# A change to a kernel

A Trainium2 kernel in Tile for eight cores. Each change is traced through the code before it is run; then its result is given, and at the end why.

## The inputs

From the reference program:

~~~python
kernel_name = 'mk_sandwich_d2_jaxref_r4_a6207f'
~~~

The reference program's inputs, by name, type and shape, before any split over the cores:

~~~text
L0_attn_x: bfloat16 [2, 1024, 512]
L0_attn_Wq: bfloat16 [512, 512]
L0_attn_bq: bfloat16 [512]
L0_attn_Wkv: bfloat16 [512, 128]
L0_attn_bkv: bfloat16 [128]
L0_ffn_w1: bfloat16 [1408, 512]
L0_ffn_w2: bfloat16 [1408, 512]
L0_ffn_w3: bfloat16 [512, 1408]
L1_attn_q_w: bfloat16 [512, 512]
L1_attn_kv_w: bfloat16 [256, 512]
L1_attn_c_w: bfloat16 [512, 512]
L1_ffn_w_gate: bfloat16 [512, 2048]
L1_ffn_w_up: bfloat16 [512, 2048]
L1_ffn_w_down: bfloat16 [2048, 512]
~~~

## The kernel

This version passes the check below.

~~~python
import numpy as np
import ml_dtypes
from concourse import mybir
import concourse.bass as bass
BF = mybir.dt.bfloat16
F32 = mybir.dt.float32
I32 = mybir.dt.int32
ACT = mybir.ActivationFunctionType
ALU = mybir.AluOpType
AX = mybir.AxisListType
ALL8 = ("core_a", "core_b", "hbm")
GROUPS = [list(range(8))]
D = 512
NH0 = 1408
HS = NH0 // 8
NI = 2048
EPS = 1e-5
PIECES = ((0, 2), (2, 6), (6, 11))
def input_shard_spec():
    return {
        "L0_ffn_w1": (ALL8, None),
        "L0_ffn_w2": (ALL8, None),
        "L0_ffn_w3": (None, ALL8),
    }
def _tables():
    inv = 1.0 / (10000.0 ** (2.0 * np.arange(16, dtype=np.float32) / 32.0))
    rope = np.zeros((8, 128, 2, 256), np.float32)
    offs = np.zeros((8, 16), np.int32)
    msk = np.zeros((8, 128, 40), np.float32)
    d = np.arange(128) % 32 // 2
    for c in range(8):
        b, j = c // 4, c % 4
        pos = np.concatenate([np.arange(128) + 128 * j, np.arange(128) + 128 * (7 - j)]).astype(np.float32)
        ang = pos[None, :] * inv[d][:, None].astype(np.float32)
        rope[c, :, 0] = np.cos(ang)
        rope[c, :, 1] = np.sin(ang)
        for t in range(3):
            if j > t:
                core, half, qo = 4 * b + t, 0, 0
            else:
                core, half, qo = 4 * b + 3 - t + j, 1, 128
            offs[c, t] = core * 512 + half * 256
            offs[c, 8 + t] = qo
            msk[c, :, t] = 1.0 if j > t else 0.0
            msk[c, :, 4 + t] = 0.0 if j > t else 1.0
        offs[c, 12] = 4 * b
        for a in range(2):
            own = (j, 7 - j)[a]
            for i in range(8):
                kb = (i % 4, 7 - i % 4)[i // 4]
                msk[c, :, 8 + 16 * a + 2 * i] = 1.0 if kb < own else 0.0
                msk[c, :, 9 + 16 * a + 2 * i] = 1.0 if kb == own else 0.0
    ident = np.eye(128, dtype=np.float32)
    tri = (np.arange(128)[:, None] <= np.arange(128)[None, :]).astype(np.float32)
    i = np.arange(32)
    sel = np.broadcast_to((i[None, None, :] % 4 == np.arange(4)[None, :, None]), (128, 4, 32)).reshape(128, 128)
    p = np.arange(128)
    spread = np.stack([(p[:, None] // 32 == p[None, :] // 32) & (p[:, None] % 32 == r) for r in range(4)], 1).reshape(128, 512)
    bf = ml_dtypes.bfloat16
    cst = np.concatenate([ident, tri, sel.astype(np.float32), spread.astype(np.float32), tri.T, (p[:, None] // 32 == np.arange(4)[None, :]).astype(np.float32)], 1)
    return rope.reshape(8, 128, 512).astype(bf), offs, msk, cst.astype(bf)
def kernel(tc, ins, outs):
    nc = tc.nc
    x, out = ins["L0_attn_x"], outs[0]
    rope_np, offs_np, msk_np, cst_np = _tables()
    rope_d = nc.inline_tensor(rope_np, name="ropetab")
    offs_d = nc.inline_tensor(offs_np, name="offstab")
    msk_d = nc.inline_tensor(msk_np, name="msktab")
    cst_d = nc.inline_tensor(cst_np, name="csttab")
    def after(inst, prereq):
        tc.add_manual_dep(inst.ins, prereq.ins.name,
                          mybir.DependencyInfo(mybir.DependencyClass.Sync, mybir.DependencyReason.DATA), reason="order")
    with tc.sbuf_pool(name="sb", bufs=1) as sb, tc.sbuf_pool(name="wk", bufs=2) as wk, \
         tc.psum_pool(name="pbig", bufs=2) as pbig, tc.psum_pool(name="pacc", bufs=2) as pacc:
        turn = [0]
        def acc(shape, dt=F32):
            turn[0] ^= 1
            return pacc.tile(shape, dt, name="acc" if turn[0] else "bcc")
        nc.scalar.preload_act_table_set("natural_log_exp_and_others")
        kvg = sb.tile([128, 8, 512], BF, name="kvg")
        ofull = [sb.tile([128, 8, D], BF, name=f"ofull{t}") for t in range(2)]
        gnorm = sb.tile([1, 8, 1], F32, name="gnorm")
        f0_cm = tc.sbuf_pool(name="f0", bufs=1)
        f0 = f0_cm.__enter__()
        e0_cm = tc.sbuf_pool(name="e0", bufs=1, side="right")
        e0 = e0_cm.__enter__()
        gall = f0.tile([8, 4], F32, name="gall")
        w12g = [f0.tile([128, 8, 8, 16 * (j1 - j0)], BF, name=f"w12g{i}") for i, (j0, j1) in enumerate(PIECES)]
        w3ga = f0.tile([128, 8, D], BF, name="w3ga")
        w3gb = f0.tile([128, 3, D], BF, name="w3gb")
        def bcast(cc, i, dst, src, pat, full, **sizes):
            inc = cc.remote_dma_broadcast_einops(dst, src, remote_sem=cc.sems[i], repeat=pat, sizes=sizes or None)
            cc.wait_inc(cc.sems[i], inc, acquire=[full])
        with tc.collective(replica_groups=GROUPS, shared_outs=[t[:] for t in (gall, *w12g, w3ga, w3gb)], sems=6) as cc:
            w1s = e0.tile([88, 2, D], BF, name="w1s")
            w2s = e0.tile([88, 2, D], BF, name="w2s")
            w3s = e0.tile([128, 4, HS], BF, name="w3s")
            nc.sync.dma_start(out=w1s[:], in_=ins["L0_ffn_w1"].rearrange("(s p) d -> p s d", p=88))
            nc.sync.dma_start(out=w2s[:], in_=ins["L0_ffn_w2"].rearrange("(s p) d -> p s d", p=88))
            nc.sync.dma_start(out=w3s[:], in_=ins["L0_ffn_w3"].rearrange("(o p) h -> p o h", p=128))
            pid = nc.sync.partition_id()
            b_ = pid // 4
            j_ = pid % 4
            xa = sb.tile([128, 2, D], BF, name="xa")
            nc.sync.dma_start(out=xa[:, 0, :], in_=x[bass.ds(b_, 1), bass.ds(j_ * 128, 128), :].rearrange("a p d -> (a p) d"))
            nc.sync.dma_start(out=xa[:, 1, :], in_=x[bass.ds(b_, 1), bass.ds(896 - j_ * 128, 128), :].rearrange("a p d -> (a p) d"))
            cst = sb.tile([128, 1028], BF, name="cst")
            nc.sync.dma_start(out=cst[:], in_=cst_d[:, :])
            ident, tri, sel, spread, low, grp = cst[:, 0:128], cst[:, 128:256], cst[:, 256:384], cst[:, 384:896], cst[:, 896:1024], cst[:, 1024:1028]
            wkv = sb.tile([128, 4, 128], BF, name="wkv")
            nc.sync.dma_start(out=wkv[:], in_=ins["L0_attn_Wkv"].rearrange("(k p) c -> p k c", p=128))
            bkv = sb.tile([1, 128], BF, name="bkv")
            nc.sync.dma_start(out=bkv[:], in_=ins["L0_attn_bkv"][:].unsqueeze(0))
            ones_f = sb.tile([128, 128], F32, name="ones_f")
            nc.vector.memset(ones_f[:], 1.0)
            ones_b = sb.tile([128, 128], BF, name="ones_b")
            nc.vector.memset(ones_b[:], 1.0)
            nhalf = sb.tile([128, 1], F32, name="nhalf")
            nc.vector.memset(nhalf[:], -0.5)
            epst = sb.tile([128, 1], F32, name="epst")
            nc.vector.memset(epst[:], EPS)
            wu_ps = pbig.tile([128, 2, 512], F32, name="big")
            warm = sb.tile([128, 512], BF, name="warm")
            nc.vector.memset(warm[:], 0.0)
            for _ in range(8):
                nc.tensor.matmul(wu_ps[:, 0], lhsT=warm[:, 0:128], rhs=warm[:], start=True, stop=True)
            last = {}
            def switch_tables(name):
                last["table"] = nc.scalar.preload_act_table_set(name)
                after(last["table"], last["act"])
            def ln_coef(src, eps=EPS, on_act=False):
                st = wk.tile([128, 6], F32, name="st", bufs=4)
                mv = wk.tile([128, 2], F32, name="mv", bufs=8)
                ve = wk.tile([128, 1], F32, name="ve", bufs=4)
                rs = wk.tile([128, 1], F32, name="rs", bufs=8)
                nc.vector.bn_stats(st[:], src)
                nc.vector.bn_aggr(mv[:], st[:])
                if on_act:
                    nc.scalar.activation(out=ve[:], in_=mv[:, 1:2], func=ACT.Ln, bias=epst[:], scale=1.0)
                    last["act"] = nc.scalar.activation(out=rs[:], in_=ve[:], func=ACT.Exp, scale=-0.5)
                else:
                    nc.vector.tensor_scalar(out=ve[:], in0=mv[:, 1:2], scalar1=eps, scalar2=None, op0=ALU.add)
                    nc.gpsimd.tensor_tensor(out=rs[:], in0=ve[:], in1=nhalf[:], op=ALU.pow)
                return mv[:, 0:1], rs[:]
            def norm(dst, src, coef):
                nc.vector.tensor_scalar(out=dst, in0=src, scalar1=coef[0], scalar2=coef[1], op0=ALU.subtract, op1=ALU.mult)
            def transpose_to(dst, src, eng="v", nm=None):
                pt = pacc.tile([128, 4, 128], BF, name=nm) if nm else acc([128, 4, 128], BF)
                for k in range(4):
                    nc.tensor.transpose(out=pt[:, k, :], in_=src[:, k * 128:(k + 1) * 128], identity=ident)
                if eng == "v":
                    nc.vector.tensor_copy(dst, pt[:])
                else:
                    nc.scalar.copy(out=dst, in_=pt[:])
            def add_ln(y, xprev, xnew, eps, on_act=True):
                m, rs = ln_coef(y, eps)
                xs = wk.tile([128, D], F32, name="xs")
                nc.vector.scalar_tensor_tensor(out=xs[:], in0=y, scalar=rs, in1=xprev, op0=ALU.mult, op1=ALU.add)
                xn = wk.tile([128, D], BF, name="xn")
                norm(xn[:], xs[:], ln_coef(xs[:]))
                c = wk.tile([128, 1], F32, name="c")
                nc.vector.scalar_tensor_tensor(out=c[:], in0=m, scalar=-1.0, in1=rs, op0=ALU.mult, op1=ALU.mult)
                if on_act:
                    nc.scalar.activation(out=xnew, in_=xs[:], func=ACT.Identity, bias=c[:], scale=1.0)
                else:
                    nc.vector.tensor_scalar(out=xnew, in0=xs[:], scalar1=c[:], scalar2=None, op0=ALU.add)
                return xn
            ps = sb.tile([128, 3], F32, name="ps")
            nc.vector.memset(ps[:], 0.0)
            junk = e0.tile([128, 2, D], BF, name="junk")
            nc.scalar.activation(out=junk[0:88], in_=w1s[:], func=ACT.Abs, accum_out=ps[0:88, 0:1])
            nc.vector.tensor_reduce(out=ps[0:88, 1:2], in_=w2s[:], axis=AX.XY, op=ALU.add, apply_absolute_value=True)
            nc.scalar.activation(out=junk[:].rearrange("p a b -> p (a b)")[:, 0:4 * HS], in_=w3s[:].rearrange("p o h -> p (o h)"), func=ACT.Abs, accum_out=ps[:, 2:3])
            gp = acc([1, 4])
            nc.tensor.matmul(gp[:, 0:3], lhsT=ones_f[:, 0:1], rhs=ps[:], start=True, stop=True)
            gs = sb.tile([1, 4], F32, name="gs")
            nc.scalar.copy(out=gs[:, 0:3], in_=gp[:, 0:3])
            bcast(cc, 0, gall[:, 0:3], gs[:, 0:3], "R p f -> S (R p) f", gall[:])
            scale_sent = cc.last_trigger
            qws = f0.tile([128, 4, D], BF, name="qws")
            after(nc.sync.dma_start(out=qws[:], in_=ins["L1_attn_q_w"].rearrange("(o p) d -> p o d", p=128)), scale_sent)
            kvws = f0.tile([128, 2, D], BF, name="kvws")
            after(nc.sync.dma_start(out=kvws[:], in_=ins["L1_attn_kv_w"].rearrange("(o p) d -> p o d", p=128)), scale_sent)
            msk = sb.tile([128, 40], F32, name="msk")
            after(nc.sync.dma_start(out=msk[:], in_=msk_d[bass.ds(pid, 1), :, :].rearrange("a p f -> (a p) f")), scale_sent)
            rope = sb.tile([128, 2, 256], BF, name="rope")
            after(nc.sync.dma_start(out=rope[:], in_=rope_d[bass.ds(pid, 1), :, :].rearrange("a p (s f) -> (a p) s f", s=2)), scale_sent)
            x1 = sb.tile([128, 2, D], F32, name="x1")
            xn1T = sb.tile([128, 4, 256], BF, name="xn1T")
            wv = wkv[:].rearrange("p k (g two d) -> p k g two d", g=4, two=2)
            bv = bkv[:].rearrange("o (g two d) -> o g two d", g=4, two=2)
            xns = [wk.tile([128, D], BF, name="xn") for t in range(2)]
            for t in range(2):
                norm(xns[t][:], xa[:, t, :], ln_coef(xa[:, t, :], on_act=True))
            w12r = e0.tile([128, 2, 4, HS], BF, name="w12r")
            pw = pbig.tile([128, 2, 512], F32, name="big")
            pwv = pw[:].bitcast(BF)
            for wi, ws in ((0, w1s), (1, w2s)):
                for k in range(4):
                    for s in range(2):
                        nc.tensor.transpose(out=pwv[:, wi, k * HS + s * 88:k * HS + (s + 1) * 88], in_=ws[:, s, k * 128:(k + 1) * 128], identity=ident[0:88, 0:88])
                nc.scalar.copy(out=w12r[:, wi].rearrange("p k h -> p (k h)"), in_=pwv[:, wi, 0:4 * HS])
            thp = pw[:, 0, 500:504]
            nc.tensor.matmul(thp[:, 0:3], lhsT=ones_f[0:8, :], rhs=gall[:, 0:3], start=True, stop=True)
            th = sb.tile([128, 3], F32, name="th")
            nth = sb.tile([128, 3], F32, name="nth")
            n_el = float(NH0 * D)
            nc.vector.tensor_scalar(out=th[:], in0=thp[:, 0:3], scalar1=0.5 / n_el, scalar2=0.5e-8, op0=ALU.mult, op1=ALU.add)
            nc.vector.tensor_scalar(out=nth[:], in0=thp[:, 0:3], scalar1=-0.5 / n_el, scalar2=-0.5e-8, op0=ALU.mult, op1=ALU.add)
            vps = []
            for t in range(2):
                xnT = wk.tile([128, 4, 128], BF, name="xnT")
                transpose_to(xnT[:], xns[t][:])
                vp = acc([128, 64])
                for k in range(4):
                    nc.tensor.matmul(vp[:], lhsT=xnT[:, k, :], rhs=wv[:, k, :, 1, :], start=(k == 0), stop=False)
                nc.tensor.matmul(vp[:], lhsT=ones_b[0:1, :], rhs=bv[:, :, 1, :], start=False, stop=True)
                vps.append(vp)
            w3ra = e0.tile([128, D], BF, name="w3ra")
            w3rb = e0.tile([48, D], BF, name="w3rb")
            pw = pbig.tile([128, 2, 512], F32, name="big")
            pwv = pw[:].bitcast(BF)
            for o in range(4):
                nc.tensor.transpose(out=pwv[:, 0, o * 128:(o + 1) * 128], in_=w3s[:, o, 0:128], identity=ident)
                nc.tensor.transpose(out=pwv[0:48, 1, o * 128:(o + 1) * 128], in_=w3s[:, o, 128:HS], identity=ident)
            nc.scalar.copy(out=w3ra[:], in_=pwv[:, 0, 0:512])
            nc.scalar.copy(out=w3rb[:], in_=pwv[0:48, 1, 0:512])
            def ternary(dst, src, wi, tmp):
                p = src.shape[0]
                nc.vector.tensor_scalar(out=tmp, in0=src, scalar1=nth[0:p, wi:wi + 1], scalar2=None, op0=ALU.is_lt)
                nc.vector.tensor_scalar(out=dst, in0=src, scalar1=th[0:p, wi:wi + 1], scalar2=None, op0=ALU.is_gt)
                nc.vector.tensor_tensor(out=dst, in0=dst, in1=tmp, op=ALU.subtract)
            for i, (j0, j1) in list(enumerate(PIECES))[0:2]:
                n = 16 * (j1 - j0)
                q = e0.tile([128, 2, 4, n], BF, name=f"w12q{i}")
                tmp = e0.tile([128, 2, 4, n], BF, name=f"w12t{i}")
                for wi in range(2):
                    ternary(q[:, wi], w12r[:, wi, :, j0 * 16:j1 * 16], wi, tmp[:, wi])
                bcast(cc, 1 + i, w12g[i][:].rearrange("p r w f -> p r (w f)"), q[:].rearrange("p w k f -> p (w k f)"), "R p f -> S p R f", w12g[i][:])
            filler = acc([128, 512])
            for _ in range(18):
                nc.tensor.matmul(filler[:], lhsT=warm[:, 0:128], rhs=warm[:], start=True, stop=True)
            for t in range(2):
                vn = wk.tile([128, 4, 1, 16], F32, name="vn")
                norm(vn[:].rearrange("p g o d -> p (g o d)"), vps[t][:], ln_coef(vps[t][:], on_act=True))
                nc.vector.tensor_tensor(out=x1[:, t, :].rearrange("p (g h d) -> p g h d", g=4, h=8),
                                        in0=xa[:, t, :].rearrange("p (g h d) -> p g h d", g=4, h=8),
                                        in1=vn[:].to_broadcast([128, 4, 8, 16]), op=ALU.add)
            for t in range(2):
                xn = wk.tile([128, D], BF, name="xn")
                m, rs = ln_coef(x1[:, t, :], on_act=True)
                nb = wk.tile([128, 1], F32, name="nb")
                nc.vector.scalar_tensor_tensor(out=nb[:], in0=m, scalar=-1.0, in1=rs, op0=ALU.mult, op1=ALU.mult)
                last["act"] = nc.scalar.activation(out=xn[:], in_=x1[:, t, :], func=ACT.Identity, bias=nb[:], scale=rs)
                transpose_to(xn1T[:, :, t * 128:(t + 1) * 128], xn[:], "s")
                if t == 0:
                    filler = acc([128, 4, 128])
                    for _ in range(12):
                        nc.tensor.matmul(filler[:], lhsT=warm[:, 0:128], rhs=xn1T[:, :, 0:128], start=True, stop=True)
            for i, (j0, j1) in list(enumerate(PIECES))[2:]:
                n = 16 * (j1 - j0)
                q = e0.tile([128, 2, 4, n], BF, name=f"w12q{i}")
                tmp = e0.tile([128, 2, 4, n], BF, name=f"w12t{i}")
                for wi in range(2):
                    ternary(q[:, wi], w12r[:, wi, :, j0 * 16:j1 * 16], wi, tmp[:, wi])
                bcast(cc, 1 + i, w12g[i][:].rearrange("p r w f -> p r (w f)"), q[:].rearrange("p w k f -> p (w k f)"), "R p f -> S p R f", w12g[i][:])
            w3qa = e0.tile([128, D], BF, name="w3qa")
            w3qb = e0.tile([48, D], BF, name="w3qb")
            w3ta = e0.tile([128, D], BF, name="w3ta")
            w3tb = e0.tile([48, D], BF, name="w3tb")
            ternary(w3qa[:], w3ra[:], 2, w3ta[:])
            ternary(w3qb[:], w3rb[:], 2, w3tb[:])
            bcast(cc, 4, w3ga[:], w3qa[:], "R (j q) o -> S (R q) j o", w3ga[:], j=8, q=16)
            bcast(cc, 5, w3gb[:], w3qb[:], "R (j q) o -> S (R q) j o", w3gb[:], j=3, q=16)
            w3_sent = cc.last_trigger
        with tc.collective(replica_groups=GROUPS, shared_outs=[t[:] for t in (kvg, gnorm, *ofull)], sems=4) as cc:
            qwT = sb.tile([128, 4, D], BF, name="qwT")
            qwR = sb.tile([128, 4, D], BF, name="qwR")
            kvT = sb.tile([128, 4, 256], BF, name="kvT")
            kwR = sb.tile([128, 4, 128], BF, name="kwR")
            cwT = sb.tile([128, 4, D], BF, name="cwT")
            def rotated(dst, src):
                d2 = dst.rearrange("p k (c two) -> p k c two", two=2)
                s2 = src.rearrange("p k (c two) -> p k c two", two=2)
                nc.scalar.mul(out=d2[:, :, :, 0], in_=s2[:, :, :, 1], mul=-1.0)
                nc.scalar.copy(out=d2[:, :, :, 1], in_=s2[:, :, :, 0])
            def prep_kv(k):
                pt = acc([128, 2, 128], BF)
                for o in range(2):
                    nc.tensor.transpose(out=pt[:, o, :], in_=kvws[:, o, k * 128:(k + 1) * 128], identity=ident)
                nc.scalar.copy(out=kvT[:, k, :], in_=pt[:].rearrange("p o c -> p (o c)"))
            def prep_q(k):
                pt = acc([128, 4, 128], BF)
                for o in range(4):
                    nc.tensor.transpose(out=pt[:, o, :], in_=qws[:, o, k * 128:(k + 1) * 128], identity=ident)
                nc.scalar.copy(out=qwT[:, k, :].rearrange("p (r g d) -> p g r d", g=4, r=4), in_=pt[:].rearrange("p g (r d) -> p g r d", r=4))
            prep = [lambda k=k: (prep_kv(k), prep_q(k)) for k in range(4)]
            e0_cm.__exit__(None, None, None)
            f1_cm = tc.sbuf_pool(name="f1", bufs=1, side="right", reuse_waits="tile")
            f1 = f1_cm.__enter__()
            offs = sb.tile([1, 16], I32, name="offs")
            after(nc.sync.dma_start(out=offs[:], in_=offs_d[bass.ds(pid, 1), :]), w3_sent)
            cws = f0.tile([128, 4, D], BF, name="cws")
            after(nc.sync.dma_start(out=cws[:], in_=ins["L1_attn_c_w"].rearrange("(o p) d -> p o d", p=128)), w3_sent)
            wg = f1.tile([128, 4, NI], BF, name="wg")
            wu = f1.tile([128, 4, NI], BF, name="wu")
            wd = f1.tile([128, 4, 4, D], BF, name="wd")
            for k in range(4):
                after(nc.sync.dma_start(out=wg[:, k], in_=ins["L1_ffn_w_gate"][k * 128:(k + 1) * 128, :]), w3_sent)
                after(nc.sync.dma_start(out=wu[:, k], in_=ins["L1_ffn_w_up"][k * 128:(k + 1) * 128, :]), w3_sent)
            switch_tables("exp_and_others")
            hd = f0.tile([128, 11, 256], BF, name="hd")
            jpairs = [(0, 1), (2, 3), (4, 5), (6, 7), (8, 9), (10,)]
            def gather(js):
                i = next(i for i, p in enumerate(PIECES) if p[0] <= js[0] < p[1])
                res = []
                for j in js:
                    jj = j - PIECES[i][0]
                    wj = f0.tile([128, 8, 8, 16], BF, name="wj", bufs=5)
                    nc.vector.tensor_copy(wj[:].rearrange("p w r q -> p r w q"), w12g[i][:, :, :, jj * 16:(jj + 1) * 16])
                    res.append(wj)
                return res
            def hidden(js, wjs):
                pgu = pbig.tile([128, 2, 2, 256], F32, name="big")
                for jn in range(len(js)):
                    for wi in range(2):
                        for k in range(4):
                            nc.tensor.matmul(pgu[:, jn, wi, :], lhsT=wjs[jn][:, wi * 4 + k].rearrange("p r q -> p (r q)"), rhs=xn1T[:, k, :], start=(k == 0), stop=(k == 3))
                return pgu
            with tc.manual_schedule(engines={mybir.EngineType.PE, mybir.EngineType.Activation, mybir.EngineType.DVE}):
                wjs = [gather(jpairs[0]), gather(jpairs[1])]
                pgu = hidden(jpairs[0], wjs.pop(0))
                for n, js in enumerate(jpairs):
                    m = len(js)
                    sg = f0.tile([128, 2, 256], F32, name="sg", bufs=2)
                    after(nc.scalar.activation(out=sg[:, 0:m], in_=pgu[:, 0:m, 0, :], func=ACT.Tanh, scale=0.5), last["table"])
                    if n + 1 < len(jpairs):
                        nxt = hidden(jpairs[n + 1], wjs.pop(0))
                    if prep:
                        prep.pop(0)()
                    if n + 2 < len(jpairs):
                        wjs.append(gather(jpairs[n + 2]))
                    nc.vector.scalar_tensor_tensor(out=hd[:, js[0]:js[0] + m, :], in0=sg[:, 0:m], scalar=1.0, in1=pgu[:, 0:m, 1, :], op0=ALU.add, op1=ALU.mult)
                    pgu = nxt
                o0 = []
                for t in range(2):
                    o = acc([128, D])
                    for j in range(11):
                        w3 = w3ga[:, j, :] if j < 8 else w3gb[:, j - 8, :]
                        nc.tensor.matmul(o[:], lhsT=hd[:, j, t * 128:(t + 1) * 128], rhs=w3, start=(j == 0), stop=(j == 10))
                    o0.append(o)
                idle = acc([128, 512])
                for _ in range(14):
                    nc.tensor.matmul(idle[:], lhsT=warm[:, 0:128], rhs=warm[:], start=True, stop=True)
            rotated(kwR[:], kvT[:, :, 0:128])
            rotated(qwR[:], qwT[:])
            cwp = f0.tile([128, 4, 4, 128], BF, name="cwp")
            for o in range(4):
                nc.scalar.copy(out=cwp[:, o].rearrange("p r (g d) -> p g r d", g=4), in_=cws[:, o, :].rearrange("p (g r d) -> p g r d", g=4, r=4))
            for r in range(4):
                pt = acc([128, 4, 128], BF)
                for o in range(4):
                    nc.tensor.transpose(out=pt[:, o, :], in_=cwp[:, o, r, :], identity=ident)
                nc.scalar.copy(out=cwT[:, r, :], in_=pt[:].rearrange("p o c -> p (o c)"))
            x2 = sb.tile([128, 2, D], F32, name="x2")
            xn2T = sb.tile([128, 4, 256], BF, name="xn2T")
            kvo = sb.tile([128, 512], BF, name="kvo")
            qT = sb.tile([128, 4, 256], BF, name="qT")
            for t in range(2):
                xn = add_ln(o0[t][:], x1[:, t, :], x2[:, t, :], 4 * EPS)
                transpose_to(xn2T[:, :, t * 128:(t + 1) * 128], xn[:], "s")
                tk = slice(t * 128, (t + 1) * 128)
                pk = acc([128, 3, 128])
                for i, w in ((0, kvT), (1, kwR)):
                    for k in range(4):
                        nc.tensor.matmul(pk[:, i, :], lhsT=w[:, k, 0:128], rhs=xn2T[:, k, tk], start=(k == 0), stop=(k == 3))
                for k in range(4):
                    nc.tensor.matmul(pk[:, 2, :], lhsT=xn2T[:, k, tk], rhs=kvT[:, k, 128:256], start=(k == 0), stop=(k == 3))
                kt1 = wk.tile([128, 128], F32, name="kt1")
                kt2 = wk.tile([128, 128], F32, name="kt2")
                nc.vector.tensor_tensor(out=kt1[:], in0=pk[:, 0, :], in1=rope[:, 0, tk], op=ALU.mult)
                nc.vector.tensor_tensor(out=kt2[:], in0=pk[:, 1, :], in1=rope[:, 1, tk], op=ALU.mult)
                nc.vector.tensor_tensor(out=kvo[:, t * 256:t * 256 + 128], in0=kt1[:], in1=kt2[:], op=ALU.add)
                nc.scalar.copy(out=kvo[:, t * 256 + 128:t * 256 + 256], in_=pk[:, 2, :])
            bcast(cc, 0, kvg[:], kvo[:], "R p f -> S p R f", kvg[:])
            kv_sent = cc.last_trigger
            f0_cm.__exit__(None, None, None)
            f2_cm = tc.sbuf_pool(name="f2", bufs=1, reuse_waits="tile")
            f2 = f2_cm.__enter__()
            scale = 1.0 / float(np.sqrt(32.0))
            limit = (60.0 / scale) ** 2
            gk_own = sb.tile([1, 1], F32, name="gkown")
            gq = sb.tile([1, 1], F32, name="gq")
            def exp_scale(q2, k2, name):
                ok = sb.tile([1, 1], F32, name=name + "k")
                nc.vector.tensor_scalar(out=ok[:], in0=q2, scalar1=k2, scalar2=limit, op0=ALU.mult, op1=ALU.is_le)
                ps_ = acc([128, 1])
                nc.tensor.matmul(ps_[:], lhsT=ones_f[0:1, :], rhs=ok[:], start=True, stop=True)
                fs = sb.tile([128, 1], F32, name=name + "s")
                nc.vector.tensor_scalar(out=fs[:], in0=ps_[:], scalar1=scale, scalar2=None, op0=ALU.mult)
                return fs, ps_
            def square_sums(nrm, src, n):
                sq = f2.tile([128, 4, 128], BF, name="sq", bufs=2)
                nc.scalar.activation(out=sq[:, 0:n], in_=src, func=ACT.Square)
                for i in range(n):
                    nc.tensor.matmul(nrm[:, i, :], lhsT=sq[:, i, :], rhs=grp, start=True, stop=True)
            def largest(dst, nrm):
                mx = wk.tile([128, 1], BF, name="nmx")
                nc.vector.tensor_reduce(out=mx[:], in_=nrm, axis=AX.XY, op=ALU.max)
                row = acc([1, 128])
                nc.tensor.matmul(row[:], lhsT=mx[:], rhs=ident, start=True, stop=True)
                nc.vector.tensor_reduce(out=dst, in_=row[:], axis=AX.X, op=ALU.max)
            knrm = acc([128, 2, 4])
            square_sums(knrm[:], kvo[:].rearrange("p (t f) -> p t f", t=2)[:, :, 0:128], 2)
            largest(gk_own[:], knrm[:])
            bcast(cc, 3, gnorm[:], gk_own[:], "R p f -> S p R f", gnorm[:])
            norm_sent = cc.last_trigger
            qnrm = [acc([128, 4, 4]) for _ in range(2)]
            for t in range(2):
                tk = slice(t * 128, (t + 1) * 128)
                pq = pbig.tile([128, 2, 4, 128], F32, name="big")
                for i, w in ((0, qwT), (1, qwR)):
                    for r in range(4):
                        for k in range(4):
                            nc.tensor.matmul(pq[:, i, r, :], lhsT=w[:, k, r * 128:(r + 1) * 128], rhs=xn2T[:, k, tk], start=(k == 0), stop=(k == 3))
                qt1 = wk.tile([128, 4, 128], BF, name="qt1")
                qt2 = wk.tile([128, 4, 128], BF, name="qt2")
                nc.vector.tensor_tensor(out=qt1[:], in0=pq[:, 0], in1=rope[:, 0, tk].unsqueeze(1).to_broadcast([128, 4, 128]), op=ALU.mult)
                nc.vector.tensor_tensor(out=qt2[:], in0=pq[:, 1], in1=rope[:, 1, tk].unsqueeze(1).to_broadcast([128, 4, 128]), op=ALU.mult)
                nc.vector.tensor_tensor(out=qT[:, :, tk], in0=qt1[:], in1=qt2[:], op=ALU.add)
                square_sums(qnrm[t][:], qT[:, :, tk], 4)
            for k in range(4):
                after(nc.sync.dma_start(out=wd[:, k], in_=ins["L1_ffn_w_down"][k * 512:(k + 1) * 512, :].rearrange("(p r) h -> p r h", r=4)), norm_sent)
            gk = sb.tile([1, 1], F32, name="gk")
            nc.vector.tensor_reduce(out=gk[:], in_=gnorm[:].rearrange("p r f -> p (r f)"), axis=AX.X, op=ALU.max)
            gqt = sb.tile([1, 2], F32, name="gqt")
            for t in range(2):
                largest(gqt[:, t:t + 1], qnrm[t][:])
            nc.vector.tensor_tensor(out=gq[:], in0=gqt[:, 0:1], in1=gqt[:, 1:2], op=ALU.max)
            fs_all, ok_ps = exp_scale(gq[:], gk[:], "all")
            okb = sb.tile([128, 1], F32, name="okb")
            nc.vector.tensor_copy(okb[:], ok_ps[:])
            flag = sb.tile([1, 1], I32, name="flag")
            nc.vector.tensor_scalar(out=flag[:], in0=gq[:], scalar1=gk[:], scalar2=limit, op0=ALU.mult, op1=ALU.is_gt)
            vals = {}
            for i, hi_ in [(t, 4096 - 256) for t in range(3)] + [(8 + t, 128) for t in range(3)] + [(12, 4)]:
                vals[i] = nc.gpsimd.value_load(offs[0:1, i:i + 1], min_val=0, max_val=hi_)
            Z, O = [None, None], [None, None]
            slots, n_acc, tot = [], {0: 0, 1: 0}, {}
            qA, qB = qT[:, :, 0:128], qT[:, :, 128:256]
            probs = {}
            def scores(n):
                kb, qb, diag, _ = slots[n]
                P = f2.tile([128, 4, 4, 128], BF, name="P", bufs=4)
                for half in range(2):
                    sp = pbig.tile([128, 2, 4, 128], F32, name="big")
                    for gi in range(2):
                        g = 2 * half + gi
                        nc.tensor.matmul(sp[:, gi], lhsT=kb[32 * g:32 * g + 32, :], rhs=qb[32 * g:32 * g + 32], start=True, stop=True, tile_position=(32 * g, 0))
                    last["act"] = nc.scalar.activation(out=P[:, 2 * half:2 * half + 2], in_=sp[:], func=ACT.Exp, scale=fs_all[:])
                if diag:
                    nc.vector.tensor_tensor(out=P[:].rearrange("p g r q -> p (g r) q"), in0=P[:].rearrange("p g r q -> p (g r) q"),
                                            in1=tri.unsqueeze(1).to_broadcast([128, 16, 128]), op=ALU.mult)
                probs[n] = P
            def weigh(n):
                P = probs.pop(n)
                for a, vblk, sblk in slots[n][3]:
                    st, sp_ = n_acc[a] == 0, n_acc[a] == tot[a] - 1
                    n_acc[a] += 1
                    for g in range(4):
                        nc.tensor.matmul(O[a][32 * g:32 * g + 32], lhsT=vblk[:, 32 * g:32 * g + 32], rhs=P[:, g], start=st, stop=sp_, tile_position=(0, 32 * g))
                    for r in range(4):
                        for g in range(4):
                            nc.tensor.matmul(Z[a][32 * g:32 * g + 32], lhsT=sblk[:, 32 * r:32 * r + 32], rhs=P[:, g, r, :], start=st and r == 0, stop=sp_ and r == 3, tile_position=(0, 32 * g))
            oT = sb.tile([128, 2, 4, 128], BF, name="oT")
            oS = f2.tile([128, 2, 4, 128], BF, name="oS")
            nc.gpsimd.memset(oS[:], 0.0)
            x3 = sb.tile([128, 2, D], F32, name="x3")
            xn3T = sb.tile([128, 2, 4, 128], BF, name="xn3T")
            def finish_attention(a):
                rz = wk.tile([128, 128], BF, name="rz")
                with nc.allow_low_precision(reason="1 / Z is a bf16 matmul operand"):
                    nc.vector.reciprocal(rz[:], Z[a][:])
                rb = pacc.tile([128, 4, 128], F32, name=("acc", "bcc")[a])
                for r in range(4):
                    nc.tensor.matmul(rb[:, r, :], lhsT=spread[:, r * 128:(r + 1) * 128], rhs=rz[:], start=True, stop=True)
                rbs = wk.tile([128, 4, 128], F32, name="rbs")
                nc.scalar.mul(out=rbs[:], in_=rb[:], mul=okb[:])
                nc.vector.tensor_tensor(out=oT[:, a], in0=O[a][:], in1=rbs[:], op=ALU.mult)
                nc.vector.tensor_tensor(out=oT[:, a], in0=oT[:, a], in1=oS[:, a], op=ALU.add)
            def safe_attention():
                kst = f2.tile([128, 4, 256], BF, name="hsA")
                nc.gpsimd.tensor_copy(kst[:], kvg[:, bass.ds(vals[12], 4), 0:256])
                kst2 = f2.tile([128, 4, 256], BF, name="kst")
                nc.gpsimd.tensor_copy(kst2[:], kvg[:, bass.ds(vals[12], 4), 256:512])
                bias = f2.tile([128, 2, 8, 128], BF, name="hsB")
                for a in range(2):
                    for i in range(8):
                        c0 = 8 + 16 * a + 2 * i
                        nc.vector.tensor_scalar(out=bias[:, a, i, :], in0=low, scalar1=msk[:, c0 + 1:c0 + 2], scalar2=msk[:, c0:c0 + 1], op0=ALU.mult, op1=ALU.add)
                nc.vector.tensor_scalar(out=bias[:], in0=bias[:], scalar1=1.0, scalar2=1e30, op0=ALU.subtract, op1=ALU.mult)
                oq = f2.tile([128, 8, 128], BF, name="d", bufs=2)
                bf_, of_ = bias[:].rearrange("p a i k -> p (a i k)"), oq[:].rearrange("p n c -> p (n c)")
                qf_ = qT[:].rearrange("p r t -> p (r t)")
                blocks = [(kst, kst2)[i // 4][:, i % 4] for i in range(8)]
                with tc.For_i(0, 2, 1) as a, tc.For_i(0, 4, 1) as r:
                    at = r * 256 + a * 128
                    qc = f2.tile([128, 128], BF, name="qc")
                    nc.vector.tensor_copy(qc[:], qf_[:, bass.ds(at, 128)])
                    bc = f2.tile([128, 8, 128], BF, name="sgl", bufs=2)
                    nc.vector.tensor_copy(bc[:].rearrange("p i k -> p (i k)"), bf_[:, bass.ds(a * 1024, 1024)])
                    oc = f2.tile([128, 128], BF, name="oc")
                    for g in range(4):
                        gs_ = slice(32 * g, 32 * g + 32)
                        sp = pbig.tile([128, 2, 4, 128], F32, name="big")
                        for i, kk in ((0, kst), (1, kst2)):
                            nc.tensor.matmul(sp[:, i], lhsT=qc[gs_, :], rhs=kk[gs_, :, 0:128], start=True, stop=True, tile_position=(32 * g, 0))
                        sm = [f2.tile([128, 4, 128], F32, name="h", bufs=3) for _ in range(2)]
                        mx = wk.tile([128, 4], F32, name="mx")
                        for i in range(2):
                            nc.vector.tensor_tensor(out=sm[i][:], in0=sp[:, i], in1=bc[:, 4 * i:4 * i + 4, :], op=ALU.add)
                            nc.vector.tensor_reduce(out=mx[:, i:i + 1], in_=sm[i][:], axis=AX.XY, op=ALU.max)
                        nc.vector.tensor_tensor(out=mx[:, 2:3], in0=mx[:, 0:1], in1=mx[:, 1:2], op=ALU.max)
                        nc.vector.tensor_scalar(out=mx[:, 3:4], in0=mx[:, 2:3], scalar1=-scale, scalar2=None, op0=ALU.mult)
                        pr = f2.tile([128, 8, 128], BF, name="ab", bufs=2)
                        zz = wk.tile([128, 4], F32, name="zz")
                        for i in range(2):
                            nc.scalar.activation(out=pr[:, 4 * i:4 * i + 4, :], in_=sm[i][:], func=ACT.Exp, scale=scale, bias=mx[:, 3:4], accum_out=zz[:, i:i + 1])
                        nc.vector.tensor_tensor(out=zz[:, 2:3], in0=zz[:, 0:1], in1=zz[:, 1:2], op=ALU.add)
                        nc.vector.reciprocal(zz[:, 3:4], zz[:, 2:3])
                        pt = pacc.tile([128, 8, 128], BF, name="acc")
                        for i in range(8):
                            nc.tensor.transpose(out=pt[:, i, :], in_=pr[:, i, :], identity=ident)
                        pT = f2.tile([128, 8, 128], BF, name="up", bufs=2)
                        nc.vector.tensor_copy(pT[:], pt[:])
                        po = pacc.tile([128, 32], F32, name="bcc")
                        for i in range(8):
                            nc.tensor.matmul(po[:], lhsT=pT[:, i, :], rhs=blocks[i][:, 128 + 32 * g:160 + 32 * g], start=(i == 0), stop=(i == 7))
                        nc.vector.tensor_scalar(out=oc[:, gs_], in0=po[:], scalar1=zz[:, 3:4], scalar2=None, op0=ALU.mult)
                    nc.vector.tensor_copy(of_[:, bass.ds(at, 128)], oc[:])
                pt = pacc.tile([128, 8, 128], BF, name="acc")
                for n in range(8):
                    nc.tensor.transpose(out=pt[:, n, :], in_=oq[:, n, :], identity=ident)
                nc.vector.tensor_copy(oS[:].rearrange("p a r t -> p r a t"), pt[:].rearrange("p (r a) t -> p r a t", a=2))
            def project(a):
                po = pacc.tile([128, D], F32, name=("acc", "bcc")[a])
                for r in range(4):
                    nc.tensor.matmul(po[:], lhsT=oT[:, a, r, :], rhs=cwT[:, r, :], start=(r == 0), stop=(r == 3))
                xn = add_ln(po[:], x2[:, a, :], x3[:, a, :], EPS, on_act=False)
                transpose_to(xn3T[:, a], xn[:], nm=("acc", "bcc")[a])
            wgv = wg[:].rearrange("p k (b c r) -> p k b r c", b=4, r=4)
            wuv = wu[:].rearrange("p k (b c r) -> p k b r c", b=4, r=4)
            def ffn1_hidden(a, hs, b):
                if b % 2 == 0:
                    big = pbig.tile([128, 2, 4, 128], F32, name="big")
                    pg = [big[:, 0], big[:, 1]]
                else:
                    pg = [pacc.tile([128, 4, 128], F32, name=nm)[:] for nm in ("acc", "bcc")]
                for wi, w in ((0, wgv), (1, wuv)):
                    for r in range(4):
                        for k in range(4):
                            nc.tensor.matmul(pg[wi][:, r, :], lhsT=w[:, k, b, r, :], rhs=xn3T[:, a, k, :], start=(k == 0), stop=(k == 3))
                sg = f2.tile([128, 4, 128], F32, name="sgl", bufs=2)
                nc.scalar.activation(out=sg[:], in_=pg[0], func=ACT.Silu)
                h = f2.tile([128, 4, 128], F32, name="h", bufs=3)
                if b % 2 == 1:
                    nc.vector.tensor_tensor(out=h[:], in0=sg[:], in1=pg[1], op=ALU.mult)
                else:
                    up = f2.tile([128, 4, 128], F32, name="up", bufs=2)
                    nc.scalar.copy(out=up[:], in_=pg[1])
                    nc.gpsimd.tensor_tensor(out=h[:], in0=sg[:], in1=up[:], op=ALU.mult)
                return h
            def ffn1_order(h):
                ab = f2.tile([128, 4, 128], F32, name="ab", bufs=2)
                for r in range(4):
                    nc.scalar.activation(out=ab[:, r, :], in_=h[:, r, :], func=ACT.Abs, scale=1.0 - r * 2.0 ** -22)
                return ab
            def ffn1_select(a, hs, b, h, ab):
                hi = f2.tile([128, 2, 128], F32, name="hi", bufs=2)
                lo = f2.tile([128, 2, 128], F32, name="lo", bufs=2)
                abv = ab[:].rearrange("p (a two) t -> p a two t", two=2)
                nc.vector.tensor_tensor(out=hi[:], in0=abv[:, :, 0, :], in1=abv[:, :, 1, :], op=ALU.max)
                nc.vector.tensor_tensor(out=lo[:], in0=abv[:, :, 0, :], in1=abv[:, :, 1, :], op=ALU.min)
                m1 = f2.tile([128, 128], F32, name="m1", bufs=2)
                m2 = f2.tile([128, 128], F32, name="m2", bufs=2)
                nc.vector.tensor_tensor(out=m1[:], in0=hi[:, 0, :], in1=hi[:, 1, :], op=ALU.min)
                nc.vector.tensor_tensor(out=m2[:], in0=lo[:, 0, :], in1=lo[:, 1, :], op=ALU.max)
                nc.vector.tensor_tensor(out=m1[:], in0=m1[:], in1=m2[:], op=ALU.max)
                d = f2.tile([128, 4, 128], F32, name="d", bufs=2)
                (nc.vector if (a, b) == (1, 3) else nc.gpsimd).tensor_tensor(out=d[:], in0=ab[:], in1=m1[:].unsqueeze(1).to_broadcast([128, 4, 128]), op=ALU.subtract)
                nc.vector.scalar_tensor_tensor(out=hs[:, b], in0=d[:], scalar=0.0, in1=h[:], op0=ALU.is_ge, op1=ALU.mult)
            def ffn1_down(a, hs):
                of = acc([128, D])
                for b in range(4):
                    for r in range(4):
                        nc.tensor.matmul(of[:], lhsT=hs[:, b, r, :], rhs=wd[:, b, r, :], start=(b == 0 and r == 0), stop=(b == 3 and r == 3))
                return of
            def finish_ffn1(a, of):
                m, rs = ln_coef(of[:])
                y = wk.tile([128, D], F32, name="xs")
                nc.vector.tensor_scalar(out=y[:], in0=of[:], scalar1=m, scalar2=rs, op0=ALU.subtract, op1=ALU.mult)
                res = wk.tile([128, D], BF, name="res")
                nc.vector.tensor_tensor(out=res[:], in0=y[:], in1=x3[:, a, :], op=ALU.add)
                bcast(cc, 1 + a, ofull[a][:], res[:], "R p f -> S p R f", ofull[a][:])
                for b in range(2):
                    ob = out[b, :, :].rearrange("(k p) d -> p k d", p=128)
                    if a == 0:
                        nc.sync.dma_start(out=ob[:, 0:4, :], in_=ofull[0][:, 4 * b:4 * b + 4, :])
                    else:
                        for j in range(4):
                            eng = nc.sync if j % 2 else nc.scalar
                            eng.dma_start(out=ob[:, 7 - j, :], in_=ofull[1][:, 4 * b + j, :])
            unsafe = nc.values_load(flag[0:1, 0:1], min_val=0, max_val=1)
            with tc.If(unsafe != 0):
                safe_attention()
            kvf = kvg[:].rearrange("p r f -> p (r f)")
            dyn = []
            for t in range(3):
                va = f2.tile([128, 128], BF, name=f"va{t}")
                vb = f2.tile([128, 128], BF, name=f"vb{t}")
                oa = f2.tile([128, 128], BF, name=f"oa{t}")
                ob = f2.tile([128, 128], BF, name=f"ob{t}")
                qd = f2.tile([128, 4, 128], BF, name=f"qd{t}")
                kd = f2.tile([128, 256], BF, name=f"kd{t}")
                nc.vector.tensor_scalar(out=oa[:], in0=sel, scalar1=msk[:, t:t + 1], scalar2=None, op0=ALU.mult)
                nc.vector.tensor_scalar(out=ob[:], in0=sel, scalar1=msk[:, 4 + t:5 + t], scalar2=None, op0=ALU.mult)
                nc.gpsimd.tensor_copy(qd[:], qT[:, :, bass.ds(vals[8 + t], 128)])
                dyn.append((kd, va, vb, oa, ob, qd))
            for t in range(3):
                kd, va, vb = dyn[t][0:3]
                nc.gpsimd.tensor_copy(kd[:], kvf[:, bass.ds(vals[t], 256)])
                nc.vector.tensor_scalar(out=va[:], in0=kd[:, 128:256], scalar1=msk[:, t:t + 1], scalar2=None, op0=ALU.mult)
                nc.vector.tensor_scalar(out=vb[:], in0=kd[:, 128:256], scalar1=msk[:, 4 + t:5 + t], scalar2=None, op0=ALU.mult)
            kst = f2.tile([128, 4, 256], BF, name="kst")
            nc.gpsimd.tensor_copy(kst[:], kvg[:, bass.ds(vals[12], 4), 0:256])
            slots += [
                (kvo[:, 0:128], qA, True, [(0, kvo[:, 128:256], sel)]),
                (kvo[:, 256:384], qB, True, [(1, kvo[:, 384:512], sel)]),
            ]
            for t in range(3):
                kd, va, vb, oa, ob, qd = dyn[t]
                slots.append((kd[:, 0:128], qd[:], False, [(0, va[:], oa[:]), (1, vb[:], ob[:])]))
            for k in range(4):
                slots.append((kst[:, k, 0:128], qB, False, [(1, kst[:, k, 128:256], sel)]))
            tot.update({a: sum(1 for s in slots for c in s[3] if c[0] == a) for a in (0, 1)})
            scores(0)
            scores(1)
            hsA = f2.tile([128, 4, 4, 128], BF, name="hsA")
            hsB = f2.tile([128, 4, 4, 128], BF, name="hsB")
            for a, nm in ((0, "acc"), (1, "bcc")):
                Z[a] = pacc.tile([128, 128], F32, name=nm)
                O[a] = pacc.tile([128, 4, 128], F32, name=nm)
            for n in range(9):
                if n + 2 < 9:
                    scores(n + 2)
                weigh(n)
                if n == 4:
                    finish_attention(0)
                    project(0)
            finish_attention(1)
            switch_tables("silu_and_others")
            project(1)
            units = [(0, hsA, b) for b in range(4)] + [(1, hsB, b) for b in range(4)]
            if True:
                hh = {}
                for n in range(len(units) + 1):
                    if n < len(units):
                        hh[n] = ffn1_hidden(*units[n])
                    if n > 0:
                        ab = ffn1_order(hh[n - 1])
                        ffn1_select(*units[n - 1], hh.pop(n - 1), ab)
                    if n == 5:
                        ofA = ffn1_down(0, hsA)
                    if n == 7:
                        finish_ffn1(0, ofA)
                finish_ffn1(1, ffn1_down(1, hsB))
            f2_cm.__exit__(None, None, None)
            f1_cm.__exit__(None, None, None)
~~~

## The check

Each version is built for the chip and then run in the instruction-level simulator with its race detector on. The run must end, and the outputs must be finite and agree with the reference within bounds. A version can fail by a data race, a semaphore race, a deadlock, NaN or inf, wrong values, a read of memory that it has not written, or a refusal by the build. The simulator fills memory that was never written with NaN and refuses most reads of bytes that still belong to an earlier tile. Tile gives a tile its slot at its first write; tiles of one tag take their slots in the order in which the code first writes them, while other ready work may be reordered; a deadlock over slots is found when the kernel is built.

## Change 1, to the kernel above

~~~diff
--- before.py
+++ after.py
@@ -294,14 +294,17 @@
                 for o in range(4):
                     nc.tensor.transpose(out=pt[:, o, :], in_=qws[:, o, k * 128:(k + 1) * 128], identity=ident)
                 nc.scalar.copy(out=qwT[:, k, :].rearrange("p (r g d) -> p g r d", g=4, r=4), in_=pt[:].rearrange("p g (r d) -> p g r d", r=4))
+            def prep_c(r):
+                pt = pbig.tile([128, 4, 128], BF, name="big")
+                for o in range(4):
+                    nc.tensor.transpose(out=pt[:, o, :], in_=cwp[:, o, r, :], identity=ident)
+                nc.vector.tensor_copy(cwT[:, r, :], pt[:].rearrange("p o c -> p (o c)"))
             prep = [lambda k=k: (prep_kv(k), prep_q(k)) for k in range(4)]
             e0_cm.__exit__(None, None, None)
             f1_cm = tc.sbuf_pool(name="f1", bufs=1, side="right", reuse_waits="tile")
             f1 = f1_cm.__enter__()
             offs = sb.tile([1, 16], I32, name="offs")
             after(nc.sync.dma_start(out=offs[:], in_=offs_d[bass.ds(pid, 1), :]), w3_sent)
-            cws = f0.tile([128, 4, D], BF, name="cws")
-            after(nc.sync.dma_start(out=cws[:], in_=ins["L1_attn_c_w"].rearrange("(o p) d -> p o d", p=128)), w3_sent)
             wg = f1.tile([128, 4, NI], BF, name="wg")
             wu = f1.tile([128, 4, NI], BF, name="wu")
             wd = f1.tile([128, 4, 4, D], BF, name="wd")
@@ -354,14 +357,6 @@
                     nc.tensor.matmul(idle[:], lhsT=warm[:, 0:128], rhs=warm[:], start=True, stop=True)
             rotated(kwR[:], kvT[:, :, 0:128])
             rotated(qwR[:], qwT[:])
-            cwp = f0.tile([128, 4, 4, 128], BF, name="cwp")
-            for o in range(4):
-                nc.scalar.copy(out=cwp[:, o].rearrange("p r (g d) -> p g r d", g=4), in_=cws[:, o, :].rearrange("p (g r d) -> p g r d", g=4, r=4))
-            for r in range(4):
-                pt = acc([128, 4, 128], BF)
-                for o in range(4):
-                    nc.tensor.transpose(out=pt[:, o, :], in_=cwp[:, o, r, :], identity=ident)
-                nc.scalar.copy(out=cwT[:, r, :], in_=pt[:].rearrange("p o c -> p (o c)"))
             x2 = sb.tile([128, 2, D], F32, name="x2")
             xn2T = sb.tile([128, 4, 256], BF, name="xn2T")
             kvo = sb.tile([128, 512], BF, name="kvo")
@@ -429,6 +424,8 @@
                 nc.vector.tensor_tensor(out=qt2[:], in0=pq[:, 1], in1=rope[:, 1, tk].unsqueeze(1).to_broadcast([128, 4, 128]), op=ALU.mult)
                 nc.vector.tensor_tensor(out=qT[:, :, tk], in0=qt1[:], in1=qt2[:], op=ALU.add)
                 square_sums(qnrm[t][:], qT[:, :, tk], 4)
+            cws = f2.tile([128, 4, D], BF, name="hsA")
+            after(nc.sync.dma_start(out=cws[:], in_=ins["L1_attn_c_w"].rearrange("(o p) d -> p o d", p=128)), norm_sent)
             for k in range(4):
                 after(nc.sync.dma_start(out=wd[:, k], in_=ins["L1_ffn_w_down"][k * 512:(k + 1) * 512, :].rearrange("(p r) h -> p r h", r=4)), norm_sent)
             gk = sb.tile([1, 1], F32, name="gk")
@@ -613,26 +610,27 @@
             unsafe = nc.values_load(flag[0:1, 0:1], min_val=0, max_val=1)
             with tc.If(unsafe != 0):
                 safe_attention()
-            kvf = kvg[:].rearrange("p r f -> p (r f)")
-            dyn = []
-            for t in range(3):
-                va = f2.tile([128, 128], BF, name=f"va{t}")
-                vb = f2.tile([128, 128], BF, name=f"vb{t}")
-                oa = f2.tile([128, 128], BF, name=f"oa{t}")
-                ob = f2.tile([128, 128], BF, name=f"ob{t}")
-                qd = f2.tile([128, 4, 128], BF, name=f"qd{t}")
-                kd = f2.tile([128, 256], BF, name=f"kd{t}")
-                nc.vector.tensor_scalar(out=oa[:], in0=sel, scalar1=msk[:, t:t + 1], scalar2=None, op0=ALU.mult)
-                nc.vector.tensor_scalar(out=ob[:], in0=sel, scalar1=msk[:, 4 + t:5 + t], scalar2=None, op0=ALU.mult)
-                nc.gpsimd.tensor_copy(qd[:], qT[:, :, bass.ds(vals[8 + t], 128)])
-                dyn.append((kd, va, vb, oa, ob, qd))
-            for t in range(3):
-                kd, va, vb = dyn[t][0:3]
-                nc.gpsimd.tensor_copy(kd[:], kvf[:, bass.ds(vals[t], 256)])
-                nc.vector.tensor_scalar(out=va[:], in0=kd[:, 128:256], scalar1=msk[:, t:t + 1], scalar2=None, op0=ALU.mult)
-                nc.vector.tensor_scalar(out=vb[:], in0=kd[:, 128:256], scalar1=msk[:, 4 + t:5 + t], scalar2=None, op0=ALU.mult)
-            kst = f2.tile([128, 4, 256], BF, name="kst")
-            nc.gpsimd.tensor_copy(kst[:], kvg[:, bass.ds(vals[12], 4), 0:256])
+            with tc.issue_after(norm_sent.ins):
+                kvf = kvg[:].rearrange("p r f -> p (r f)")
+                dyn = []
+                for t in range(3):
+                    va = f2.tile([128, 128], BF, name=f"va{t}")
+                    vb = f2.tile([128, 128], BF, name=f"vb{t}")
+                    oa = f2.tile([128, 128], BF, name=f"oa{t}")
+                    ob = f2.tile([128, 128], BF, name=f"ob{t}")
+                    qd = f2.tile([128, 4, 128], BF, name=f"qd{t}")
+                    kd = f2.tile([128, 256], BF, name=f"kd{t}")
+                    nc.vector.tensor_scalar(out=oa[:], in0=sel, scalar1=msk[:, t:t + 1], scalar2=None, op0=ALU.mult)
+                    nc.vector.tensor_scalar(out=ob[:], in0=sel, scalar1=msk[:, 4 + t:5 + t], scalar2=None, op0=ALU.mult)
+                    nc.gpsimd.tensor_copy(qd[:], qT[:, :, bass.ds(vals[8 + t], 128)])
+                    dyn.append((kd, va, vb, oa, ob, qd))
+                for t in range(3):
+                    kd, va, vb = dyn[t][0:3]
+                    nc.gpsimd.tensor_copy(kd[:], kvf[:, bass.ds(vals[t], 256)])
+                    nc.vector.tensor_scalar(out=va[:], in0=kd[:, 128:256], scalar1=msk[:, t:t + 1], scalar2=None, op0=ALU.mult)
+                    nc.vector.tensor_scalar(out=vb[:], in0=kd[:, 128:256], scalar1=msk[:, 4 + t:5 + t], scalar2=None, op0=ALU.mult)
+                kst = f2.tile([128, 4, 256], BF, name="kst")
+                nc.gpsimd.tensor_copy(kst[:], kvg[:, bass.ds(vals[12], 4), 0:256])
             slots += [
                 (kvo[:, 0:128], qA, True, [(0, kvo[:, 128:256], sel)]),
                 (kvo[:, 256:384], qB, True, [(1, kvo[:, 384:512], sel)]),
@@ -645,21 +643,26 @@
             tot.update({a: sum(1 for s in slots for c in s[3] if c[0] == a) for a in (0, 1)})
             scores(0)
             scores(1)
-            hsA = f2.tile([128, 4, 4, 128], BF, name="hsA")
-            hsB = f2.tile([128, 4, 4, 128], BF, name="hsB")
             for a, nm in ((0, "acc"), (1, "bcc")):
                 Z[a] = pacc.tile([128, 128], F32, name=nm)
                 O[a] = pacc.tile([128, 4, 128], F32, name=nm)
+            cwp = f2.tile([128, 4, 4, 128], BF, name="hsB")
+            for o in range(4):
+                nc.vector.tensor_copy(cwp[:, o].rearrange("p r (g d) -> p g r d", g=4), cws[:, o, :].rearrange("p (g r d) -> p g r d", g=4, r=4))
             for n in range(9):
                 if n + 2 < 9:
                     scores(n + 2)
                 weigh(n)
+                if n < 4:
+                    prep_c(n)
                 if n == 4:
                     finish_attention(0)
                     project(0)
             finish_attention(1)
             switch_tables("silu_and_others")
             project(1)
+            hsA = f2.tile([128, 4, 4, 128], BF, name="hsA")
+            hsB = f2.tile([128, 4, 4, 128], BF, name="hsB")
             units = [(0, hsA, b) for b in range(4)] + [(1, hsB, b) for b in range(4)]
             if True:
                 hh = {}
~~~

### Trace

1. Hunks, in order.
 - `prep_c(r)` is defined: a PSUM tile of tag "big" (bf16 [128,4,128]), four transposes of `cwp`, and a vector copy to `cwT[:, r, :]`.
 - `cws` leaves pool f0 along with its DMA ordered behind `w3_sent`.
 - The f0 tile `cwp`, its four scalar copies and the four `acc` transpose rounds into `cwT` are removed.
 - `cws` returns as `f2.tile([128, 4, D], BF, name="hsA")`, loaded after `norm_sent`.
 - The `dyn`/`kst` block goes inside `tc.issue_after(norm_sent.ins)`, its statements otherwise the same.
 - `cwp` returns as f2 tag "hsB", written by vector copies after `scores(1)`.
 - `prep_c(n)` runs for n = 0..3 in the attention loop.
 - The FFN tiles `hsA` and `hsB` are now created after `project(1)`.

2. `prep_c`: are the operands legal, and is the name bound? `cwp` is a local of `kernel`, bound before the first `prep_c(0)` call, so the closure resolves. The transposes write bf16 from bf16 into PSUM with a unit step and 128-element runs, each starting at a multiple of 256 bytes. Every pair of elements fills an aligned word, the form the Trainium skill's PSUM page gives as landing correctly. The copy out is VectorE reading PSUM and writing SBUF, which is legal. The tile holds 4·128·2 = 1024 bytes per partition, and tag "big" already holds 4096-byte tiles, so the slot size is unchanged.

3. Does `prep_c` jam tag "big" (bufs=2)? At n=0 the order is: `scores(2)` takes two tiles, each released by its Exp; `weigh(0)` takes none; `prep_c(0)` takes one, released by the vector copy. At n=1, `scores(3)` takes two more, and so on. At n=3 the last `prep_c` runs; at n=4 there is none. Each release depends only on the tile's own reader, so no cycle comes from this tag. PSUM totals 2·2 banks for "big" plus 2+2 for acc and bcc, which is 8, as before.

4. Is `cwT` complete before its reader? `project(0)` runs at n=4 and reads `cwT[:, r, :]` for r = 0..3. `prep_c(0..3)` are issued at n = 0..3, and Tile tracks the read after write. In this position the order is right.

5. The removed `acc` calls: four calls went, an even number, so `turn[0]` keeps its parity, and later `acc(...)` calls get the same tags as before. The removed scalar copies carried no manual `after`. The DMA's `w3_sent` ordering is replaced by `norm_sent`. These close.

6. Space and shape: `cws` is 4·512·2 = 4096 bytes and `cwp` is 4·4·128·2 = 4096 bytes. FFN `hsA` and `hsB` are also 4096 each. The f2 tags do not grow, and f0 shrinks by 8192 bytes. No space problem arises.

7. Who uses tags "hsA" and "hsB" of f2 (bufs=1 for both), in the order of the code's writes?
 - `cws` (hsA): written by the DMA in the hunk after the `qnrm` loop.
 - `safe_attention()`, called inside `with tc.If(unsafe != 0)`: `kst = f2.tile([128, 4, 256], BF, name="hsA")`, written by `nc.gpsimd.tensor_copy(kst[:], ...)`; then `bias = f2.tile([128, 2, 8, 128], BF, name="hsB")`, written by vector `tensor_scalar`.
 - After the If: `cwp` (hsB), written by `nc.vector.tensor_copy(cwp[:, o]..., cws[:, o, :]...)`, which reads `cws`.
 - Last: FFN `hsA`, `hsB`.
 The diff leaves `safe_attention` alone, so both names remain in it.

8. Question: can the `kst` inside the If get the one slot of hsA? The slot belongs to `cws` from its DMA write. It is released when every accessor of `cws` has finished, and the last accessors are the four `cwp` copies, traced after the If. So `kst` waits for the `cwp` copies.

9. Could the `cwp` copies be scheduled ahead of the If to break this? They are vector work and their data, `cws`, is ready, so a reordering is conceivable by data alone. But `cwp` needs the one slot of hsB, and the tiles of that tag are first written in code order: `bias`, inside the If, comes before `cwp`. `bias` is released only after its reads in the If, the last being the copies into `bc` from `bf_`. So the `cwp` copies wait for the If.

10. The cycle: the If holds the write of `kst`; `kst` needs hsA from `cws`; `cws` needs the `cwp` copies; the `cwp` copies need hsB after `bias`; `bias` is in the same If. An If block is scheduled as one unit, so it cannot be half run while the outside copies happen. Does it matter that `unsafe` may be 0 at run time? No: slots are assigned while the kernel is scheduled, and both branches' instructions are in the schedule whatever the flag.

11. Was this sharing sound before? Formerly the first hsA and hsB writes were in the If, and the FFN tiles came later. No outer tile was live across the branch, so `kst` and `bias` took free slots. The new element is a `cws` that is written before the If and read after it.

12. Other tags of tiles that the If creates, among them "kst", "d", "sgl", "h", "ab", "up": none has an outer tile written before the If and read after it. The later `kst` of tag "kst" is written after the If, as before. These raise nothing.

13. The `issue_after(norm_sent.ins)` wrapper: `norm_sent` is `cc.last_trigger`, whose `.ins` the `after` helper already uses. The block's instructions on the trigger's engine are queued behind the trigger; the trigger itself depends on `gk_own`, which comes from `kvo` and not from this block. No cycle comes from the wrapper.

14. FFN tiles: `hsA` follows `cws` and `kst`, and `hsB` follows `bias` and `cwp`, whose last readers are the `prep_c(3)` transposes. Those orders would be fine if the If could be placed.

15. Weighing: the one fault is the slot cycle of steps 8 to 10. It does not depend on timing or data, and it is met during scheduling at build, before any simulated run could reach NaN or a race. The forecast is a deadlock over slots: `kst` in the If waits on `cws`, which is read only after the If.

Verdict before the run: it deadlocks (chance of passing: 4 in 100).

### Result

The version deadlocked.

~~~text
concourse.bass_interp.DeadlockException: Deadlock detected!
Tile hsA_971 (needed by I-970, BassTileConditionalBlock from kernel.py::611) is waiting for a slot of tag 'hsA' (without tag= or offset=, a tile's tag is its name) of pool 'f2' (bufs=1); all of that tag's slots are held by hsA_858.
If the tiles on a line above must be live at the same time, raise bufs= for their tag or give some of them another tag.
Core 0, ins I-1227, InstTensorCopy from kernel.py::633 deadlocked waiting for instruction I-974, InstTensorCopy from kernel.py::492 to start in instruction I-1227
Core 0, ins I-1230, InstMatmult from kernel.py::456 deadlocked waiting for instruction I-1141, InstMatmult from kernel.py::514 to start in instruction I-1230
Core 0, ins I-1231, InstMatmult from kernel.py::456 deadlocked waiting for instruction I-1141, InstMatmult from kernel.py::514 to start in instruction I-1231
Core 0, ins I-1231, InstMatmult from kernel.py::456 deadlocked waiting for instruction I-1230, InstMatmult from kernel.py::456 to start in instruction I-1231
Core 0, ins I-1232, InstActivation from kernel.py::457 deadlocked waiting for instruction I-1231, InstMatmult from kernel.py::456 to complete in instruction I-1232
Core 0, ins I-1232, InstActivation from kernel.py::457 deadlocked waiting for instruction I-1230, InstMatmult from kernel.py::456 to complete in instruction I-1232
Core 0, ins I-1232, InstActivation from kernel.py::457 deadlocked waiting for instruction I-1141, InstMatmult from kernel.py::514 to start in instruction I-1232
Core 0, ins I-1234, InstMatmult from kernel.py::456 deadlocked waiting for instruction I-1230, InstMatmult from kernel.py::456 to start in instruction I-1234
Core 0, ins I-1235, InstMatmult from kernel.py::456 deadlocked waiting for instruction I-1230, InstMatmult f
~~~

## Trying a fix

Steps 8 to 10 already found this: in the message `hsA_858` is `cws`, which holds the one slot of tag 'hsA' in pool 'f2', and `hsA_971` is the `kst` needed by the If, I-970. The message is cut, but its slot line suffices. `cws` needs a slot outside the If's tags.

~~~diff
--- before.py
+++ after.py
@@ -425,5 +425,5 @@
                 nc.vector.tensor_tensor(out=qT[:, :, tk], in0=qt1[:], in1=qt2[:], op=ALU.add)
                 square_sums(qnrm[t][:], qT[:, :, tk], 4)
-            cws = f2.tile([128, 4, D], BF, name="hsA")
+            cws = f2.tile([128, 4, D], BF, name="P", bufs=4)
             after(nc.sync.dma_start(out=cws[:], in_=ins["L1_attn_c_w"].rearrange("(o p) d -> p o d", p=128)), norm_sent)
             for k in range(4):
~~~

Tag "P" is not used in the If, so `kst` gets hsA and `bias` gets hsB; `cwp` follows `bias`. `cws` and a `P` tile are both 4096 bytes, so no space is added. The new risk is the rotation of four slots: `cws` and the tiles of `scores(0)` to `scores(2)` fill it, and `scores(3)` waits for `cws` or for a tile that `weigh` has read. Neither wait leads back to `scores(3)`. A hidden fault remains possible. Chance of passing: 85 in 100.

The patched version passed the check.

The patched version passed, which shows that the slot cycle is gone. It cures the fault and adds no order to the block. It was not run on a chip. Given up is one of the four "P" slots, held by `cws` until the `cwp` copies. The cause says "`cws` needs a slot outside the If's tags"; moving `kst` off "hsA" would break the same wait.

## Why change 1 failed

Two rules decide the case. Tiles of one tag are first written in code order, as the check states, and a Tile If is scheduled as one unit, so it cannot start while an outer tile that it does not use holds the one slot of a bufs=1 tag that its body writes. Before the change nothing held "hsA" or "hsB" at the If: the FFN tiles were written after it, so the block found both slots free.

On a chip. The build stops while the instructions are being ordered, so no program exists and nothing reaches a chip.

The trace in hindsight. Steps 7 to 10 decided it and hold. The message shows the "hsA" half; the "hsB" half of step 9 rests on the code-order rule and is not shown by it. The patched version changes only the tag of `cws`, with that tag's `bufs=4`, and leaves `bias` before `cwp` on "hsB", so that order alone is harmless. Its pass agrees with the closings on `prep_c`, the order of `cwT`, the `acc` parity and the `issue_after` block, none of which was run alone. No second fault showed.

To carry over. When a tile written before a Tile If and read after it is moved onto a tag, look for that tag inside the If body and count whether the slots still free there suffice; with bufs=1, as here, none is left. Check also whether the reader that would free the slot writes a tile whose tag the body uses first.
